# A change to a kernel

A Trainium2 kernel in Tile for eight cores. Each change is traced through the code before it is run; then its result is given, and at the end why.

## The inputs

From the reference program:

~~~python
kernel_name = 'mk_perceiver_d1_seqx_r4_47c91e'
~~~

The reference program's inputs, by name, type and shape, before any split over the cores:

~~~text
x: bfloat16 [64, 32, 512]
ctx_1024: bfloat16 [64, 257, 256]
L0_xattn_Wq: bfloat16 [512, 2048]
L0_xattn_Wk: bfloat16 [256, 2048]
L0_xattn_Wv: bfloat16 [256, 2048]
L0_xattn_Wo: bfloat16 [2048, 512]
L0_xattn_gq: bfloat16 [128]
L0_xattn_gk: bfloat16 [128]
L0_attn_key: bfloat16 [2, 512, 512]
L0_attn_value: bfloat16 [2, 512, 512]
L0_attn_Wqkv: bfloat16 [1536, 512]
L0_attn_Wproj: bfloat16 [512, 512]
L0_attn_bproj: bfloat16 [512]
L0_ffn_gate_w: bfloat16 [8, 512]
L0_ffn_gate_b: bfloat16 [8]
L0_ffn_bias: bfloat16 [8]
L0_ffn_w1: bfloat16 [8, 352, 512]
L0_ffn_b1: bfloat16 [8, 352]
L0_ffn_w2: bfloat16 [8, 512, 352]
L0_ffn_b2: bfloat16 [8, 512]
~~~

## The kernel

This version passes the check below.

~~~python
import concourse.bass as bass
from concourse import mybir
from concourse.masks import make_identity
from concourse.kernels.custom_comms.mesh import (
    tile_mesh_allgather_device,
    tile_mesh_alltoall_device,
)
F32 = mybir.dt.float32
BF = mybir.dt.bfloat16
I32 = mybir.dt.int32
AF = mybir.ActivationFunctionType
OP = mybir.AluOpType
AX = mybir.AxisListType
ET = mybir.EngineType
GROUPS = [list(range(8))]
BIG = 3.0e38
def input_shard_spec():
    return {}
def kernel(tc, ins, outs):
    nc = tc.nc
    P = 128
    NB, SQ, T, C, D, H = 8, 32, 257, 256, 512, 16
    EPS = 1e-5
    x, ctx = ins["x"], ins["ctx_1024"]
    out = outs[0]
    ORDERED = {ET.PE, ET.Activation, ET.DVE, ET.SP, ET.Pool}
    with (
        tc.sbuf_pool(name="const", bufs=1) as cpool,
        tc.sbuf_pool(name="wts", bufs=1) as wpool,
        tc.sbuf_pool(name="act", bufs=1) as apool,
        tc.sbuf_pool(name="work", bufs=2) as work,
        tc.sbuf_pool(name="small", bufs=5) as small,
        tc.psum_pool(name="psk", bufs=3) as psk,
        tc.psum_pool(name="psm", bufs=2) as psm,
        tc.manual_schedule(engines=ORDERED),
    ):
        wk = wpool.tile([P, 2, 2048], BF, name="wk", tag="s8")
        wq = wpool.tile([P, 4, 2048], BF, name="wq", tag="s1")
        qs = wpool.tile([P, H, 256], BF, name="qs", tag="s2b")
        sqq = wpool.tile([P, NB, H, SQ], BF, name="sqq", tag="s2c")
        wpp = wpool.tile([P, 2, 4, 512], BF, name="wpp", tag="s2a")
        wpn = apool.tile([P, 4, 512], BF, name="wpn", tag="oT")
        wp = wpool.tile([P, 2, 4, 4, P], BF, name="wp")
        ctxn = wpool.tile([P, NB, 2, C], BF, name="ctxn", tag="cn")
        ctx3 = wpool.tile([P, NB, C], BF, name="ctx3")
        wv = wpool.tile([P, 2, 2048], BF, name="wv")
        xs = apool.tile([P, 2, D], BF, name="xs")
        sm = cpool.tile([16, 896], BF, name="sm")
        smT = cpool.tile([P, 7, 16], BF, name="smT")
        gcol = cpool.tile([P, 2], BF, name="gcol")
        ident = cpool.tile([P, P], BF, name="ident")
        ones = cpool.tile([P, 32], BF, name="ones")
        bp = wpool.tile([P, D], BF, name="bp")
        b2p = wpool.tile([P, D], BF, name="b2p")
        gb = wpool.tile([P, 2, 8], BF, name="gb")
        gbs = wpool.tile([P, 8], F32, name="gbs")
        gqk = cpool.tile([P, 1], F32, name="gqk")
        def bases(eng):
            pid = eng.partition_id()
            par = pid // 4
            quad = pid % 4
            return [par * 16 + quad * 4, quad * 4 - par * 16 + 17]
        ctxf = ctx[:, :, :].rearrange("b t c -> (b t) c")
        ctxr = ctx[:, :, :].rearrange("(i r) t c -> r i t c", r=32)
        xf_ = x[:, :, :].rearrange("b q d -> (b q) d")
        def pos(b):
            t, p = b // 4, b % 4
            i = p // 2 if t == 0 else 1 - p // 2
            return t, p, i, p % 2
        OFF = [0] * 4 + [15] * 4
        ctxTt = {}
        def load_ctxT(b):
            t, p, i, cl = pos(b)
            ctxTt[b] = wpool.tile([P, 2, 272], BF, name="ctxT", bufs=4)
            r0 = (base[cl] + (32 * i + 2 * t)) * T - OFF[b]
            nc.sync.dma_start_transpose(out=ctxTt[b][:], in_=ctxf[bass.ds(r0, 272), :])
        def cT(b, cc):
            return ctxTt[b][:, cc, OFF[b] : OFF[b] + T]
        def load_xs(b, eng, bs):
            t, p, i, cl = pos(b)
            r0 = (bs[cl] + (32 * i + 2 * t)) * SQ
            eng.dma_start(out=xs[32 * p : 32 * p + 32, t, :], in_=xf_[bass.ds(r0, 32), :])
        def sidx(b):
            t, p, i, cl = pos(b)
            return 4 * t + 2 * i + cl
        def load_ctxn(t):
            for b in range(4 * t, 4 * t + 4):
                t, p, i, cl = pos(b)
                nc.sync.dma_start(
                    out=ctxn[:, b, :, :],
                    in_=ctxr[bass.ds(base[cl] + 2 * t, 1), i, 0:256, :].rearrange("o (k p) c -> p (o k) c", p=P),
                )
            for cl in range(2):
                nc.sync.dma_start(
                    out=ctx3[0:1, 4 * t : 4 * t + 4, :].rearrange("p (i l) c -> p l i c", l=2)[:, cl],
                    in_=ctxr[bass.ds(base[cl] + 2 * t, 1), :, 256, :],
                )
        wkv = ins["L0_xattn_Wk"][:, :].rearrange("(k p) n -> p k n", p=P)
        wqv = ins["L0_xattn_Wq"][:, :].rearrange("(k p) n -> p k n", p=P)
        def load_wk(eng, j):
            eng.dma_start(out=wk[:, :, 512 * j : 512 * j + 512], in_=wkv[:, :, 512 * j : 512 * j + 512])
        load_wk(nc.scalar, 0)
        nc.scalar.preload_act_table_set("natural_log_exp_and_others")
        base = bases(nc.sync)
        load_ctxT(0)
        for j in range(1, 4):
            load_wk(nc.sync, j)
        for b in range(2):
            load_xs(b, nc.sync, base)
        load_ctxT(1)
        make_identity(nc, ident[:])
        pbase = bases(nc.gpsimd)
        for b in (4, 5, 6, 7, 2, 3):
            load_xs(b, nc.gpsimd, pbase)
        nc.vector.memset(sm[:], 0.0)
        nc.vector.memset(ones[:], 1.0)
        eps_t = cpool.tile([P, 1], F32, name="eps")
        nc.vector.memset(eps_t[:], EPS)
        for i, nm_ in enumerate(("L0_xattn_gq", "L0_xattn_gk")):
            nc.scalar.dma_start(out=gcol[:, i : i + 1], in_=ins[nm_][:].unsqueeze(1))
        def LSM():
            nc.sync.dma_start(out=sm[0:8, 0:512], in_=ins["L0_ffn_gate_w"][:, :])
            nc.sync.dma_start(out=sm[0:8, 512:768], in_=ins["L0_ffn_b1"][:, 0:256])
            nc.sync.dma_start(out=sm[0:8, 768:896], in_=ins["L0_ffn_b1"][:, 224:352])
        def LSMT():
            nc.sync.dma_start_transpose(out=smT[:], in_=sm[:])
        for j in range(4):
            nc.sync.dma_start(out=wq[:, :, 512 * j : 512 * j + 512], in_=wqv[:, :, 512 * j : 512 * j + 512])
        load_ctxT(2)
        load_ctxT(3)
        nc.sync.dma_start(
            out=wpn[:], in_=ins["L0_attn_Wproj"][:, :].rearrange("(a p) n -> p a n", p=P)
        )
        NPB = 2
        pbuf = [apool.tile([P, 4, 384], BF, name=f"pbuf{i}") for i in range(NPB)]
        for i in range(NPB):
            nc.vector.memset(pbuf[i][:, :, 256:384], 0.0)
        nc.vector.memset(b2p[:], 0.0)
        nc.vector.memset(ctx3[:], 0.0)
        def MS():
            for t in range(2):
                nc.gpsimd.memset(a2i[t][:], 0.0)
            nc.gpsimd.memset(combp[:], 0.0)
        warm = psm.tile([P, P], F32, name="warm", tag="m")
        for _ in range(30):
            nc.tensor.matmul(warm[:], lhsT=ident[:], rhs=ident[:], start=True, stop=True)
        sqt, rkt, mnt, smt = {}, {}, {}, {}
        st = {}
        def rsqrt(v, eng):
            y = small.tile([P, 1], F32, name="nry")
            if eng == "act":
                nc.scalar.activation(out=y[:], in_=v, func=AF.Ln, bias=eps_t[:], scale=1.0)
                nc.scalar.activation(out=y[:], in_=y[:], func=AF.Exp, scale=-0.5)
                return y
            a = small.tile([P, 1], F32, name="nra")
            n = small.tile([P, 1], F32, name="nrn")
            t = small.tile([P, 1], F32, name="nrt")
            nc.vector.tensor_scalar(out=a[:], in0=v, scalar1=EPS, scalar2=None, op0=OP.add)
            nc.vector.tensor_scalar(
                out=t[:].bitcast(I32), in0=a[:].bitcast(I32), scalar1=1, scalar2=None,
                op0=OP.logical_shift_right,
            )
            nc.vector.tensor_scalar(out=n[:], in0=a[:], scalar1=-0.5, scalar2=None, op0=OP.mult)
            nc.vector.tensor_scalar(
                out=y[:].bitcast(I32), in0=t[:].bitcast(I32), scalar1=-1.0, scalar2=float(0x5F3759DF),
                op0=OP.mult, op1=OP.add,
            )
            for _ in range(2):
                nc.vector.scalar_tensor_tensor(
                    out=t[:], in0=y[:], scalar=n[:], in1=y[:], op0=OP.mult, op1=OP.mult
                )
                nc.vector.scalar_tensor_tensor(
                    out=y[:], in0=t[:], scalar=1.5, in1=y[:], op0=OP.add, op1=OP.mult
                )
            return y
        def transpose_half(dst, src, eng):
            tp = psm.tile([P, 4, P], BF, name="tp", tag="m")
            for k in range(4):
                nc.tensor.transpose(tp[:, k, :], src[:, k * P : (k + 1) * P], ident[:])
            if eng == "act":
                nc.scalar.copy(out=dst, in_=tp[:])
            else:
                nc.vector.tensor_copy(out=dst, in_=tp[:])
        kbt = {}
        def K(b, hp):
            if hp == 0:
                kbt[b] = apool.tile([P, H, T], BF, name=f"kb{b}", tag=f"kb{b % 3}")
            if hp % 2 == 0:
                sqt[b, hp // 2] = work.tile([P, 4, T], BF, name="sq", bufs=4)
            sq = sqt[b, hp // 2]
            kp = psk.tile([P, 2, 512], F32, name="kp", tag="k")
            for i in range(2):
                h = 2 * hp + i
                for cc in range(2):
                    nc.tensor.matmul(
                        kp[:, i, 0:T], lhsT=wk[:, cc, h * P : (h + 1) * P], rhs=cT(b, cc),
                        start=(cc == 0), stop=(cc == 1),
                    )
            kd = kbt[b][:, 2 * hp : 2 * hp + 2, :]
            if hp in ((0, 4) if b < 7 else (0, 3, 4)):
                nc.vector.tensor_copy(out=kd, in_=kp[:, :, 0:T])
            else:
                nc.scalar.copy(out=kd, in_=kp[:, :, 0:T])
            dst = sq[:, 2 * (hp % 2) : 2 * (hp % 2) + 2, :]
            eng = nc.gpsimd if hp % 2 == 0 and not (b == NB - 1 and hp == 6) else nc.vector
            eng.tensor_tensor(out=dst, in0=kd, in1=kd, op=OP.mult)
        def S(b, gp):
            ss = psk.tile([P, 2, 512], F32, name="ss", tag="k")
            for i in range(2):
                sq = sqt.pop((b, 2 * gp + i))
                for j in range(4):
                    nc.tensor.matmul(
                        ss[32 * j : 32 * j + 32, i, 0:T], lhsT=ones[:, 0:32], rhs=sq[:, j, :],
                        start=True, stop=True, tile_position=(0, 32 * j),
                    )
            rk = work.tile([P, 2, T], F32, name="rk", bufs=5)
            nc.scalar.activation(out=rk[:], in_=ss[:, :, 0:T], func=AF.Ln, bias=eps_t[:], scale=1.0 / 128.0)
            st["rk", b, gp] = rk
            for i in range(2):
                rkt[b, 2 * gp + i] = rk[:, i, :]
        def S2(b, gp):
            rk = st["rk", b, gp]
            nc.scalar.activation(out=rk[:], in_=rk[:], func=AF.Exp, scale=-0.5)
        def Cc(b, g):
            if b == NB - 1:
                if g % 2 == 0:
                    st["sp7"] = psk.tile([P, 2, 512], F32, name="sp7", tag="k")
                sp = st["sp7"][:, g % 2, :]
            else:
                sp = psm.tile([P, 512], F32, name="sp", tag="m")[:]
            for j in range(4):
                h = 4 * g + j
                nc.tensor.matmul(
                    sp[32 * j : 32 * j + 32, 0:T], lhsT=qs[:, h, b * SQ : (b + 1) * SQ], rhs=kbt[b][:, h, :],
                    start=True, stop=True, tile_position=(0, 32 * j),
                )
            if g == 0:
                mnt[b] = small.tile([P, 4], F32, name="mn", bufs=4)
                smt[b] = small.tile([P, 4], F32, name="sme", bufs=4)
            st["sp", b, g] = sp
            if b < NB - 1:
                Cr(b, g)
        def Cr(b, g):
            sp = st["sp", b, g]
            rk = rkt[b, g]
            nc.vector.tensor_tensor_reduce(
                out=rk, in0=sp[:, 0:T], in1=rk, scale=rq[:, b * 4 + g : b * 4 + g + 1], scalar=-BIG,
                op0=OP.mult, op1=OP.max, accum_out=mnt[b][:, g : g + 1],
            )
            if g % 2 == 1 or b == NB - 1:
                m2 = mnt[b][:, g - 1 : g + 1] if b < NB - 1 else mnt[b][:, g : g + 1]
                nc.vector.tensor_scalar(out=m2, in0=m2, scalar1=-1.0, scalar2=None, op0=OP.mult)
        def E(b, g):
            rk = rkt.pop((b, g))
            pb_ = pbuf[b % NPB]
            nc.scalar.activation(
                out=pb_[:, g, 0:T], in_=rk, func=AF.Exp, bias=mnt[b][:, g : g + 1], scale=1.0,
                accum_out=smt[b][:, g : g + 1],
            )
        def F(b, g2):
            pb_ = pbuf[b % NPB]
            s2 = smt[b][:, 2 * g2 : 2 * g2 + 2]
            nc.vector.reciprocal(out=s2, in_=s2)
            for g in (2 * g2, 2 * g2 + 1):
                nc.vector.tensor_scalar(
                    out=pb_[:, g, 0:258], in0=pb_[:, g, 0:258], scalar1=smt[b][:, g : g + 1], scalar2=None,
                    op0=OP.mult,
                )
        pTt, avTt = {}, {}
        def Tr(b, parts=(0, 1, 2, 3)):
            if b not in pTt:
                pTt[b] = work.tile([P, 12, P], BF, name="pT")
            lo, hi = parts[0], parts[-1] + 1
            nc.sync.dma_start_transpose(
                out=pTt[b][:, 3 * lo : 3 * hi, :], in_=pbuf[b % NPB][:, lo:hi, :].rearrange("p g t -> p (g t)")
            )
        def TrP(g2):
            if g2 == 0:
                pTt[7] = work.tile([P, 12, P], BF, name="pT")
                st["tpP"] = psk.tile([P, 16, P], BF, name="tpP", tag="k")
            tpP = st["tpP"]
            for i in range(6):
                g, c = 2 * g2 + i // 3, i % 3
                nc.tensor.transpose(
                    tpP[:, 8 * g2 + i, :], pbuf[7 % NPB][:, g, c * P : (c + 1) * P], ident[:]
                )
        def TrPe(g2):
            tpP = st["tpP"]
            cp = nc.vector.tensor_copy if g2 == 0 else nc.scalar.copy
            cp(out=pTt[7][:, 6 * g2 : 6 * g2 + 6, :], in_=tpP[:, 8 * g2 : 8 * g2 + 6, :])
        def V(b, cc):
            if b % 4 == 0 and cc == 0:
                avTt[b // 4] = apool.tile([P, 2, H, P], BF, name="avT")
            avT = avTt[b // 4]
            pTv = pTt[b][:].rearrange("p (g c) n -> p g c n", c=3)
            if b == NB - 1:
                if cc == 0:
                    st["avp"] = psk.tile([P, 2, 512], F32, name="avp7", tag="k")
                ap_ = st["avp"][:, cc, :]
            else:
                ap_ = psm.tile([P, 512], F32, name="avp", tag="m")[:]
            for ch in range(3):
                lw = ctxn[:, b, ch, cc * P : (cc + 1) * P] if ch < 2 else ctx3[:, sidx(b), cc * P : (cc + 1) * P]
                nc.tensor.matmul(
                    ap_.rearrange("p (g n) -> p g n", g=4), lhsT=lw, rhs=pTv[:, :, ch, :],
                    start=(ch == 0), stop=(ch == 2),
                )
            st["avq", b, cc] = ap_
            if b < 5:
                Ve(b, cc)
        def Ve(b, cc):
            avT, ap_ = avTt[b // 4], st["avq", b, cc]
            cp = nc.scalar.copy if b == NB - 1 and cc == 0 else nc.vector.tensor_copy
            cp(
                out=avT[:, cc, :, (b % 4) * SQ : (b % 4 + 1) * SQ],
                in_=ap_.rearrange("p (h q) -> p h q", h=H),
            )
        xT = work.tile([P, 4, 256], BF, name="xT", tag="t2", bufs=3)
        rq = apool.tile([P, 32], F32, name="rq")
        def LN1(t):
            st_ = small.tile([P, 6], F32, name="lnst")
            nc.vector.bn_stats(out=st_[:], in_=xs[:, t, :])
            mv = small.tile([P, 2], F32, name="lnmv")
            nc.vector.bn_aggr(out=mv[:], in_=st_[:])
            st["mv1", t] = mv
        def LN1b(t):
            mv = st["mv1", t]
            rs = rsqrt(mv[:, 1:2], "act")
            xn = work.tile([P, D], BF, name="xn", tag="t1", bufs=5)
            nc.vector.tensor_scalar(
                out=xn[:], in0=xs[:, t, :], scalar1=mv[:, 0:1], scalar2=rs[:], op0=OP.subtract, op1=OP.mult
            )
            st["ln1", t] = xn
        def LT1(t):
            transpose_half(xT[:, :, t * P : (t + 1) * P], st["ln1", t], "dve")
        def GQK():
            nc.vector.tensor_scalar(
                out=gqk[:], in0=gcol[:, 0:1], scalar1=float(128.0**-0.5), scalar2=None, op0=OP.mult
            )
            nc.vector.tensor_tensor(out=gqk[:], in0=gqk[:], in1=gcol[:, 1:2], op=OP.mult)
        def Q(hp):
            qp_ = psm.tile([P, 2, 256], F32, name="qps", tag="m")
            for i in range(2):
                h = 2 * hp + i
                for k in range(4):
                    nc.tensor.matmul(
                        qp_[:, i, :], lhsT=wq[:, k, h * P : (h + 1) * P], rhs=xT[:, k, :],
                        start=(k == 0), stop=(k == 3),
                    )
            nc.scalar.copy(out=qs[:, 2 * hp : 2 * hp + 2, :], in_=qp_[:])
            src = qs[:, 2 * hp : 2 * hp + 2, :].rearrange("p h (b q) -> p h b q", b=NB)
            nc.vector.tensor_tensor(
                out=sqq[:, :, 2 * hp : 2 * hp + 2, :].rearrange("p b h q -> p h b q"),
                in0=src, in1=src, op=OP.mult,
            )
            nc.vector.tensor_scalar(
                out=qs[:, 2 * hp : 2 * hp + 2, :], in0=qs[:, 2 * hp : 2 * hp + 2, :], scalar1=gqk[:],
                scalar2=None, op0=OP.mult,
            )
        def RQ():
            rqp = psm.tile([P, 32], F32, name="rqp", tag="m")
            for b in range(NB):
                for g in range(4):
                    nc.tensor.matmul(
                        rqp[:, b * 4 + g : b * 4 + g + 1], lhsT=sqq[:, b, 4 * g : 4 * g + 4, :],
                        rhs=ones[:, 0:1], start=True, stop=True,
                    )
            nc.scalar.activation(out=rq[:], in_=rqp[:], func=AF.Ln, bias=eps_t[:], scale=1.0 / 128.0)
            nc.scalar.activation(out=rq[:], in_=rq[:], func=AF.Exp, scale=-0.5)
        x1 = apool.tile([P, 2, D], F32, name="x1")
        x2 = apool.tile([P, 2, D], F32, name="x2")
        a2i = [apool.tile([P, 8, P], BF, name=f"a2i{t}") for t in range(2)]
        wts = {}
        def WV(hf, h4):
            if h4 == 0:
                st["oT", hf] = apool.tile([P, H, P], BF, name="oT")
            oT, avT = st["oT", hf], avTt[hf]
            op_ = psm.tile([P, 4, P], F32, name="op", tag="m")
            for i in range(4):
                h = 4 * h4 + i
                for cc in range(2):
                    nc.tensor.matmul(
                        op_[:, i, :], lhsT=wv[:, cc, h * P : (h + 1) * P], rhs=avT[:, cc, h, :],
                        start=(cc == 0), stop=(cc == 1),
                    )
            if hf == 0:
                nc.vector.tensor_copy(out=oT[:, 4 * h4 : 4 * h4 + 4, :], in_=op_[:])
            else:
                nc.scalar.copy(out=oT[:, 4 * h4 : 4 * h4 + 4, :], in_=op_[:])
        def WO(hf, h4):
            if h4 == 0:
                st["xo", hf] = psk.tile([P, 2, 512], F32, name="xo", tag="k")[:, 0, :]
            xo, wo = st["xo", hf], wts["wo"]
            for h in range(4 * h4, 4 * h4 + 4):
                nc.tensor.matmul(xo, lhsT=st["oT", hf][:, h, :], rhs=wo[:, h, :], start=(h == 0), stop=(h == 15))
        def X1(hf):
            nc.vector.tensor_tensor(out=x1[:, hf, :], in0=st["xo", hf], in1=xs[:, hf, :], op=OP.add)
        def X1s(hf):
            st_ = small.tile([P, 6], F32, name="lnst")
            nc.vector.bn_stats(out=st_[:], in_=x1[:, hf, :])
            mv = small.tile([P, 2], F32, name="lnmv")
            nc.vector.bn_aggr(out=mv[:], in_=st_[:])
            st["mv2", hf] = mv
        def X1b(hf):
            mv = st["mv2", hf]
            rs = rsqrt(mv[:, 1:2], "act")
            xn = work.tile([P, D], BF, name="xn", tag="t1", bufs=5)
            nc.vector.tensor_scalar(
                out=xn[:], in0=x1[:, hf, :], scalar1=mv[:, 0:1], scalar2=rs[:], op0=OP.subtract, op1=OP.mult
            )
            st["xn", hf] = xn
        def TR2(hf):
            xT2 = work.tile([P, 4, P], BF, name="xT2", tag="t1", bufs=5)
            transpose_half(xT2[:], st["xn", hf], "act")
            st["xT2", hf] = xT2
        def QK(hf, w):
            if w == 0:
                st["qkT", hf] = work.tile([P, 2, 4, P], BF, name="qkT", tag="t2", bufs=3)
            qkT, xT2 = st["qkT", hf], st["xT2", hf]
            if hf == 0:
                if w == 0:
                    st["qkp"] = psk.tile([P, 2, 4, P], F32, name="qkp", tag="k")
                qkp = st["qkp"][:, w]
            else:
                qkp = psm.tile([P, 4, P], F32, name="qkp", tag="m")[:]
            for g in range(4):
                for k in range(4):
                    nc.tensor.matmul(
                        qkp[:, g, :], lhsT=wts["wqkv"][:, g, w, k, :], rhs=xT2[:, k, :],
                        start=(k == 0), stop=(k == 3),
                    )
            st["qkp", hf, w] = qkp
            if hf == 1:
                QKe(hf, w)
        def QKe(hf, w):
            nc.scalar.copy(out=st["qkT", hf][:, w, :, :], in_=st["qkp", hf, w])
        def VV(hf):
            vp = psm.tile([P, 512], F32, name="vp", tag="m")
            for k in range(4):
                nc.tensor.matmul(
                    vp[:].rearrange("p (g n) -> p g n", g=4), lhsT=st["xT2", hf][:, k, :], rhs=wts["wqkv"][:, :, 2, k, :],
                    start=(k == 0), stop=(k == 3),
                )
            vs = work.tile([P, H, SQ], BF, name="vs", tag="t1", bufs=5)
            nc.scalar.copy(out=vs[:], in_=vp[:].rearrange("p (h n) -> p h n", h=H))
            st["vs", hf] = vs
        def SA(hf, i2):
            qkT = st["qkT", hf]
            if i2 == 0:
                st["e", hf] = work.tile([P, 4, 4, 32], F32, name="e", tag="t2", bufs=3)
            e = st["e", hf]
            sa = psk.tile([P, 2, 512], F32, name="sa", tag="k")
            for g in range(4):
                for ii in range(2):
                    i = 2 * i2 + ii
                    for b4 in range(4):
                        nc.tensor.matmul(
                            sa[32 * b4 : 32 * b4 + 32, ii, 32 * g : 32 * g + 32],
                            lhsT=qkT[32 * i : 32 * i + 32, 0, g, 32 * b4 : 32 * b4 + 32],
                            rhs=qkT[32 * i : 32 * i + 32, 1, g, 32 * b4 : 32 * b4 + 32],
                            start=True, stop=True, tile_position=(32 * i, 32 * b4),
                        )
            sav = sa[:, :, 0:128].rearrange("p i (g k) -> p i g k", g=4)
            amx = small.tile([P, 2, 4], F32, name="amx")
            nc.vector.tensor_reduce(out=amx[:], in_=sav, axis=AX.X, op=OP.max)
            nc.vector.tensor_tensor(
                out=e[:, 2 * i2 : 2 * i2 + 2, :, :], in0=sav,
                in1=amx[:].unsqueeze(3).to_broadcast([P, 2, 4, 32]), op=OP.subtract,
            )
        def SM(hf):
            e = st["e", hf]
            pa = work.tile([P, 4, 4, 32], F32, name="pa", tag="t2", bufs=3)
            asm = small.tile([P, 16], F32, name="asm")
            pan = work.tile([P, 16, 32], BF, name="pan", tag="t1", bufs=5)
            paT = work.tile([P, 16, 32], BF, name="paT", tag="t1", bufs=5)
            for i2 in range(2):
                sl = slice(2 * i2, 2 * i2 + 2)
                nc.scalar.activation(out=pa[:, sl], in_=e[:, sl], func=AF.Exp, scale=float(32.0**-0.5))
            if hf == 1:
                nc.scalar.preload_act_table_set("silu_and_others")
            st["pa", hf], st["asm", hf], st["pan", hf], st["paT", hf] = pa, asm, pan, paT
        def SMn(hf):
            pa, asm, pan, paT = st["pa", hf], st["asm", hf], st["pan", hf], st["paT", hf]
            for i2 in range(2):
                sl = slice(8 * i2, 8 * i2 + 8)
                pv = pa[:].rearrange("p i g k -> p (i g) k")[:, sl, :]
                nc.vector.tensor_reduce(out=asm[:, sl], in_=pv, axis=AX.X, op=OP.add)
                nc.vector.reciprocal(out=asm[:, sl], in_=asm[:, sl])
                nc.vector.tensor_tensor(
                    out=pan[:, sl, :], in0=pv, in1=asm[:, sl].unsqueeze(2).to_broadcast([P, 8, 32]), op=OP.mult
                )
                nc.vector.transpose(
                    out=paT[:, sl, :].rearrange("p a q -> p (a q)"),
                    in_=pan[:, sl, :].rearrange("p a q -> p (a q)"),
                )
        def AV(hf):
            ca = psk.tile([P, 2, 512], F32, name="ca", tag="k")
            for h in sorted(range(H), key=lambda h: h % 4):
                for p in range(4):
                    t_, p_, i, cl = pos(4 * hf + p)
                    pt = 2 * cl + i
                    hc = h ^ 2 if hf == 1 else h
                    nc.tensor.matmul(
                        ca[32 * pt : 32 * pt + 32, 0, 32 * hc : 32 * hc + 32],
                        lhsT=st["vs", hf][32 * p : 32 * p + 32, h, :],
                        rhs=st["paT", hf][32 * p : 32 * p + 32, (h % 4) * 4 + h // 4, :],
                        start=True, stop=True, tile_position=(32 * p, 32 * pt),
                    )
            for cl in range(2):
                for k1 in range(2):
                    src = ca[64 * cl : 64 * cl + 64, 0, :].rearrange("p (m k c q) -> p m k c q", m=4, k=2, c=2)[
                        :, :, :, k1, :
                    ]
                    dst = a2i[hf][64 * cl : 64 * cl + 64, :, :].rearrange(
                        "p (s m) (k c q) -> p m s k c q", s=2, k=2, c=2
                    )[:, :, cl ^ k1, :, k1, :]
                    if k1 == 0 or hf == 0:
                        nc.vector.tensor_copy(out=dst, in_=src)
                    else:
                        nc.scalar.copy(out=dst, in_=src)
        w1f = ins["L0_ffn_w1"][:, :, :].rearrange("e h d -> (e h) d")
        w2f = ins["L0_ffn_w2"][:, :, :].rearrange("e d h -> (e d) h")
        wov = ins["L0_xattn_Wo"][:, :].rearrange("(k p) n -> p k n", p=P)
        def LW1(s):
            tg = {2: "kb2", 3: "kb0"}.get(s, f"w1T{s}")
            t = (apool if s > 1 else wpool).tile([P, 4, 704], BF, name=f"w1T{s}", tag=tg)
            wts["w1", s] = t
            nc.sync.dma_start_transpose(out=t[:], in_=w1f[704 * s : 704 * s + 704, :])
        def LW2(c, s):
            if s == 0:
                wts["w2", c] = wpool.tile([P, 4096], BF, name=f"w2T{c}", tag=("s2a", "s2c", "s8")[c])
            c0 = (0, 128, 224)[c]
            t = wts["w2", c]
            nc.sync.dma_start_transpose(
                out=t[:, 2048 * s : 2048 * s + 2048].unsqueeze(1), in_=w2f[2048 * s : 2048 * s + 2048, c0 : c0 + P]
            )
        def LWO(k):
            if k == 0:
                wts["wo"] = wpool.tile([P, H, D], BF, name="wo", tag="s1")
            nc.sync.dma_start(out=wts["wo"][:, 4 * k : 4 * k + 4, :], in_=wov[:, 4 * k : 4 * k + 4, :])
        def LQKV():
            wqn = wpool.tile([P, 12, 512], BF, name="wqn", tag="s1")
            src = ins["L0_attn_Wqkv"][:, :].rearrange("(g hh c n) d -> hh c n g d", g=4, hh=4, c=3)
            dst = wqn[:].rearrange("p (g c) d -> p c g d", g=4)
            for hh in range(4):
                for c in range(3):
                    nc.sync.dma_start(out=dst[32 * hh : 32 * hh + 32, c, :, :], in_=src[hh, c])
            wts["wqn"] = wqn
        def LQKV2():
            wqkv = wpool.tile([P, 4, 3, 4, P], BF, name="wqkv")
            for i in range(2):
                nc.sync.dma_start_transpose(
                    out=wqkv[:, 2 * i : 2 * i + 2].rearrange("p g c k n -> p (g c k) n"),
                    in_=wts["wqn"][:, 6 * i : 6 * i + 6, :].rearrange("p a d -> p (a d)"),
                )
            wts["wqkv"] = wqkv
        def LWP(s_, a):
            if True:
                if True:
                    for cl in range(2):
                        xx = (cl + s_) % 2
                        nc.gpsimd.tensor_copy(
                            out=wpp[:, s_, a, :].rearrange("p (m c i n) -> p c m i n", m=4, c=2, i=2)[:, cl],
                            in_=wpn[:, a, :].rearrange("p (i x m n) -> p x m i n", i=2, x=2, m=4)[:, xx],
                        )
        def LWP2():
            for s_ in range(2):
                nc.sync.dma_start_transpose(
                    out=wp[:, s_].rearrange("p a m n -> p (a m) n"),
                    in_=wpp[:, s_].rearrange("p a n -> p (a n)"),
                )
        def LB():
            nc.sync.dma_start(out=bp[:], in_=ins["L0_attn_bproj"][:].partition_broadcast(P))
            nc.sync.dma_start(out=b2p[0:8, :], in_=ins["L0_ffn_b2"][:, :])
            nc.sync.dma_start(out=gb[:, 0, :], in_=ins["L0_ffn_gate_b"][:].partition_broadcast(P))
            nc.sync.dma_start(out=gb[:, 1, :], in_=ins["L0_ffn_bias"][:].partition_broadcast(P))
        def GB():
            nc.vector.tensor_tensor(out=gbs[:], in0=gb[:, 0, :], in1=gb[:, 1, :], op=OP.add)
        def LWV():
            nc.sync.dma_start(out=wv[:], in_=ins["L0_xattn_Wv"][:, :].rearrange("(k p) n -> p k n", p=P))
        b1f = cpool.tile([P, 3, 8], F32, name="b1f")
        def B1():
            nc.vector.tensor_copy(out=b1f[:], in_=smT[:, 4:7, 0:8])
        def BP(hf):
            nc.gpsimd.tensor_tensor(
                out=x2[64:128, 1 - hf, :], in0=x1[64:128, hf, :], in1=bp[64:128, :], op=OP.add
            )
            nc.gpsimd.tensor_tensor(out=x2[0:64, hf, :], in0=x1[0:64, hf, :], in1=bp[0:64, :], op=OP.add)
        guard = cpool.tile([P, 1], BF, name="guard")
        def A2A(o):
            if o == 0:
                for src in (pTt[6][:, 0, 0:1], wts["w1", 3][:, 0, 0:1], wts["w2", 2][:, 4095:4096]):
                    nc.gpsimd.tensor_copy(out=guard[:], in_=src)
            if o == 0:
                lt = apool.tile([P, 4096], BF, name="late0", tag="kb1")
            else:
                lt = wpool.tile([P, 4096], BF, name="late1", tag="s2b")
            st["a2o", o] = lt[:, 0:1024].rearrange("p (r t) -> p r t", r=8)
            st["cb", o] = lt[:, 1024:2048].rearrange("p (e t) -> p e t", e=8)
            st["fin", o] = lt[:, 2048:2560]
            st["xT3", o] = lt[:, 2560:3072].rearrange("p (k t) -> p k t", k=4)
            st["xL3", o] = lt[:, 3072:3584].rearrange("p (k t) -> p k t", k=4)
            tile_mesh_alltoall_device(tc, st["a2o", o], a2i[o][:], replica_groups=GROUPS)
        combp = apool.tile([P, 2, P], BF, name="combp")
        combT = apool.tile([P, 2, P], BF, name="combT")
        def PJ(o):
            xo = psm.tile([P, 512], F32, name="xp", tag="m")
            for r in range(8):
                nc.tensor.matmul(
                    xo[:].rearrange("p (a n) -> p a n", a=4), lhsT=st["a2o", o][:, r, :],
                    rhs=wp[:, r // 4, :, r % 4, :], start=(r == 0), stop=(r == 7),
                )
            st["xp", o] = xo
        def X2(o):
            nc.vector.tensor_tensor(out=x2[:, o, :], in0=st["xp", o][:], in1=x2[:, o, :], op=OP.add)
        def LN3(o):
            src = x2[:, o, :]
            st_ = small.tile([P, 6], F32, name="lnst")
            nc.vector.bn_stats(out=st_[:], in_=src)
            mv = small.tile([P, 2], F32, name="lnmv")
            nc.vector.bn_aggr(out=mv[:], in_=st_[:])
            rs = rsqrt(mv[:, 1:2], "act" if o == 0 else "dve")
            nm = small.tile([P, 1], F32, name="lnnm")
            nc.vector.tensor_scalar(
                out=nm[:], in0=mv[:, 0:1], scalar1=rs[:], scalar2=-1.0, op0=OP.mult, op1=OP.mult
            )
            st["ln3", o] = (mv, rs, nm)
        def LN3b(o):
            src = x2[:, o, :]
            mv, rs, nm = st["ln3", o]
            xh = work.tile([P, D], BF, name="xh", tag="t1", bufs=5)
            nc.scalar.activation(out=xh[:], in_=src, func=AF.Identity, bias=nm[:], scale=rs[:])
            xf = work.tile([P, D], F32, name="xf", tag="t2", bufs=3)
            nc.vector.tensor_scalar(
                out=xf[:], in0=src, scalar1=mv[:, 0:1], scalar2=rs[:], op0=OP.subtract, op1=OP.mult
            )
            st["xh", o], st["xf", o] = xh, xf
        def XL3(o):
            xl = work.tile([P, D], BF, name="xl", tag="t1", bufs=5)
            nc.vector.tensor_tensor(out=xl[:], in0=st["xf", o][:], in1=st["xh", o][:], op=OP.subtract)
            st["xl", o] = xl
        def TR3(o):
            transpose_half(st["xT3", o], st["xh", o], "act")
        def TR3b(o):
            transpose_half(st["xL3", o], st["xl", o], "dve")
        def GT(o):
            gp = psm.tile([P, 8], F32, name="gp", tag="m")
            for k in range(8):
                src = st["xT3", o] if k < 4 else st["xL3", o]
                nc.tensor.matmul(
                    gp[:], lhsT=src[:, k % 4, :], rhs=smT[:, k % 4, 0:8], start=(k == 0), stop=(k == 7)
                )
            gs = small.tile([P, 8], F32, name="gs")
            nc.vector.tensor_tensor(out=gs[:], in0=gp[:], in1=gbs[:], op=OP.add)
            m8 = small.tile([P, 8], F32, name="m8")
            nc.vector.max(out=m8[:], in_=gs[:])
            nm1 = small.tile([P, 1], F32, name="nm1")
            ge = small.tile([P, 8], F32, name="ge")
            nc.vector.tensor_scalar(
                out=nm1[:], in0=m8[:, 0:1], scalar1=m8[:, 1:2], scalar2=-0.5, op0=OP.add, op1=OP.mult
            )
            msk = small.tile([P, 8], F32, name="msk")
            nc.vector.tensor_scalar(
                out=msk[:], in0=gs[:], scalar1=m8[:, 1:2], scalar2=0.5, op0=OP.is_ge, op1=OP.mult
            )
            st["ge", o], st["msk", o], st["gs", o], st["nm1", o] = ge, msk, gs, nm1
        def GTt(o):
            nc.scalar.activation(
                out=st["ge", o][:], in_=st["gs", o][:], func=AF.Tanh, bias=st["nm1", o][:], scale=1.0
            )
        def GT2(o):
            nc.vector.scalar_tensor_tensor(
                out=combp[:, o, 0:8], in0=st["ge", o][:], scalar=1.0, in1=st["msk", o][:],
                op0=OP.add, op1=OP.mult,
            )
        def CB(o):
            ct = psm.tile([P, P], BF, name="ct", tag="m")
            nc.tensor.transpose(ct[:], combp[:, o, :], ident[:])
            nc.scalar.copy(out=combT[:, o, :], in_=ct[:])
            for e4 in range(2):
                cbp = psm.tile([P, 4, P], F32, name="cbp", tag="m")
                for i in range(4):
                    ee = 4 * e4 + i
                    nc.tensor.matmul(
                        cbp[:, i, :], lhsT=combp[:, o, ee : ee + 1].to_broadcast([P, P]), rhs=ident[:],
                        start=True, stop=True,
                    )
                dst = st["cb", o][:, 4 * e4 : 4 * e4 + 4, :]
                if e4 == 0:
                    nc.vector.tensor_copy(out=dst, in_=cbp[:])
                else:
                    nc.scalar.copy(out=dst, in_=cbp[:])
        hms = []
        hsl = []
        def FB(o):
            st["yy", o] = psk.tile([P, 2, 512], F32, name=f"y{o}", tag="k")
            st["y", o] = st["yy", o][:, 0, :]
            cs = slice(0, D) if o == 0 else slice(0, D // 2)
            nc.tensor.matmul(st["y", o][:, cs], lhsT=combT[:, o, :], rhs=b2p[:, cs], start=True, stop=False)
        def FZ(o, ee, eng="dve"):
            zp = psk.tile([P, 3, P], F32, name="zp", tag="k")
            if ee == 0:
                st["hma", o] = wpool.tile([P, 8, 3, P], BF, name=f"hma{o}", tag=("s1", "cn")[o])
            hs = st["hma", o][:, ee]
            for hc, off in enumerate((0, 128, 224)):
                c0_ = (ee % 2) * 352 + off
                for k in range(4):
                    nc.tensor.matmul(
                        zp[:, hc, :], lhsT=wts["w1", ee // 2][:, k, c0_ : c0_ + P], rhs=st["xT3", o][:, k, :],
                        start=(k == 0), stop=(k == 3),
                    )
            for hc in range(3):
                nc.scalar.activation(
                    out=hs[:, hc, :], in_=zp[:, hc, :], func=AF.Silu, bias=b1f[:, hc, ee : ee + 1], scale=1.0
                )
            hsl.append((o, hs, ee, eng))
        def FM():
            o, hs, ee, eng = hsl.pop(0)
            (nc.vector if eng == "dve" else nc.gpsimd).tensor_tensor(
                out=hs, in0=hs, in1=st["cb", o][:, ee, :].unsqueeze(1).to_broadcast([P, 3, P]), op=OP.mult
            )
            hms.append((o, hs, ee))
        def FYc(o, hm, ee, cs):
            for hc in range(3):
                kk = 96 if hc == 1 else P
                nc.tensor.matmul(
                    st["y", o][:, cs], lhsT=hm[0:kk, hc, :],
                    rhs=wts["w2", hc][0:kk, ee * D + cs.start : ee * D + cs.stop],
                    start=False, stop=(ee == 7 and hc == 2),
                )
        def FY():
            o, hm, ee = hms.pop(0)
            FYc(o, hm, ee, slice(0, D) if o == 0 else slice(0, D // 2))
        def FF(o, n, eng="dve"):
            FZ(o, n, eng)
            FM()
            if len(hms) > 1:
                FY()
        def FL():
            while hms:
                FY()
        def FL2():
            cs = slice(D // 2, D)
            st["y", 1] = st["yy", 1][:, 1, :]
            nc.tensor.matmul(st["y", 1][:, cs], lhsT=combT[:, 1, :], rhs=b2p[:, cs], start=True, stop=False)
            for ee in range(8):
                FYc(1, st["hma", 1][:, ee], ee, slice(D // 2, D))
        def FE(o, c0_=0, c1_=D):
            nc.vector.tensor_tensor(
                out=st["fin", o][:, c0_:c1_], in0=st["y", o][:, c0_:c1_], in1=x2[:, o, c0_:c1_], op=OP.add
            )
        outw = out[:, :, :].rearrange("(jm e) q d -> e q jm d", e=4)
        outv = out[:, :, :].rearrange("(j m e) q d -> j e q m d", j=4, e=4)
        def OUT(o, c0_=0, c1_=D):
            w = c1_ - c0_
            if o == 0:
                every = apool.tile([P, 8, w], BF, name="every0", tag="avT")
            else:
                every = wpool.tile([P, 8, w], BF, name=f"every1_{c0_}", tag="s1" if c0_ == 0 else "wv")
            tile_mesh_allgather_device(
                tc, every[:], st["fin", o][:, c0_:c1_], "R p f -> S p R f", replica_groups=GROUPS
            )
            ev_ = every[:].rearrange("p (s m) d -> p s m d", s=2)
            n = 0
            for k2 in range(2):
                e = 2 * k2 if o == 0 else 2 * (1 - k2)
                eng = nc.sync if k2 == 0 or o == 0 else nc.scalar
                eng.dma_start(
                    out=outw[e][:, 8 * o : 8 * o + 8, c0_:c1_], in_=every[64 * k2 : 64 * k2 + 32, :, :]
                )
            for s_ in range(2):
                for k2 in range(2):
                    for k1 in (1,):
                        j = (k1 + s_) % 2 + 2 * o
                        e = (2 * k2 if o == 0 else 2 * (1 - k2)) + k1
                        blk = 32 * (2 * k2 + k1)
                        eng = nc.sync if (n % 2 == 0 or o == 0) else nc.scalar
                        eng.dma_start(out=outv[j, e][:, :, c0_:c1_], in_=ev_[blk : blk + 32, s_, :, :])
                        n += 1
        ev = {}
        def at(t, fn, *a):
            ev.setdefault(t, []).append((fn, a))
        kb = [8 * b for b in range(NB)]
        QB = 9
        c0 = QB + 10
        cslot = []
        for b in range(NB):
            for g2 in range(2):
                t = kb[b] + ((10, 14) if b < 5 else (9, 12) if b == 5 else (8, 11.5))[g2]
                lo = c0 if not cslot else cslot[-1] + 2
                cslot.append(max(t, lo))
        tr = [cslot[2 * b + 1] + 4 for b in range(NB)]
        at(0.5, LN1, 1)
        at(2.5, LN1b, 1)
        at(2.05, LN1, 0)
        at(3.6, LN1b, 0)
        at(5.1, LT1, 1)
        at(6.2, LT1, 0)
        at(12, MS)
        at(8.6, GQK)
        at(10, LSM)
        at(17.6, LSMT)
        at(24, B1)
        at(0, load_ctxn, 0)
        at(0, LWV)
        at(0, load_ctxn, 1)
        at(0, LW1, 0)
        at(0, LW1, 1)
        for i in range(8):
            at(9.5 + i, LWP, i // 4, i % 4)
        at(10, load_ctxT, 4)
        at(28.3, LQKV)
        at(34.5, LQKV2)
        at(36, LB)
        at(17, load_ctxT, 5)
        at(17.5, LWP2)
        at(26, load_ctxT, 6)
        at(34, load_ctxT, 7)
        at(52, GB)
        for b in range(NB):
            for hp in range(8):
                at(kb[b] + hp, K, b, hp)
        for hp in range(8):
            at(QB + hp, Q, hp)
        at(QB + 9, RQ)
        for b in range(NB):
            for g2, so in enumerate((6, 10 if b < 5 else 9 if b < 7 else 8)):
                at(kb[b] + so + (1.3 if b + g2 == 0 else 0), S, b, g2)
                at(kb[b] + so + (2 if b + g2 == 0 else 1 if b < 7 or g2 == 0 else 0.4), S2, b, g2)
            for g in range(4):
                cs = cslot[2 * b + g // 2]
                if b == NB - 1:
                    at(64.1 if g < 2 else 64.5, Cc, b, g)
                    at(64.55, Cr, b, g)
                    at(64.6 if g < 2 else 64.72, E, b, g)
                    if g % 2 == 1:
                        at((64.7, 64.73)[g // 2], F, b, g // 2)
                        at((64.75, 64.752)[g // 2], TrP, g // 2)
                    continue
                at(cs + 0.01, Cc, b, g)
                at(cs + (2 + g % 2 if b < 6 else 1.2 + 0.6 * (g % 2)), E, b, g)
                if g % 2 == 1:
                    at(cs + (3.5 if b < 6 else 2.2), F, b, g // 2)
            if b < NB - 1:
                at(tr[b], Tr, b)
        tr[6], tr[7] = 61.8, 66
        vt = [tr[b] + 6 for b in range(NB)]
        vt[0], vt[1], vt[3], vt[4], vt[5] = 32, 36, 47.3, 55.2, 62.1
        vt[6], vt[7] = 64.59, 67
        for b in range(NB):
            at(vt[b], V, b, 0)
            at(vt[b] + (1 if b < 4 else 0.005), V, b, 1)
        for k in range(4):
            at(42.3, LWO, k)
        at(tr[4] + 0.3, LW2, 0, 0)
        at(tr[4] + 0.3, LW2, 0, 1)
        at(53, LW1, 2)
        at(tr[5] + 0.3, LW2, 1, 0)
        at(tr[5] + 0.3, LW2, 1, 1)
        at(60.2, LW1, 3)
        at(65.9, LW2, 2, 0)
        at(65.9, LW2, 2, 1)
        for h4 in range(4):
            at((50.3, 53.3, 53.6, 54.3)[h4], WV, 0, h4)
            at((52.5, 54.4, 55.1, 55.8)[h4], WO, 0, h4)
        at(56.8, X1, 0)
        at(60.4, X1s, 0)
        at(60.5, BP, 0)
        at(62, X1b, 0)
        at(64.58, TR2, 0)
        at(64.753, TrPe, 0)
        at(64.753, TrPe, 1)
        at(64.756, QKe, 0, 0)
        at(64.756, QKe, 0, 1)
        at(63.5, Ve, 5, 0)
        at(63.5, Ve, 5, 1)
        at(67.006, Ve, 7, 0)
        at(67.007, Ve, 7, 1)
        at(64.6, QK, 0, 0)
        at(64.754, QK, 0, 1)
        at(64.9, Ve, 6, 0)
        at(64.9, Ve, 6, 1)
        at(67.02, VV, 0)
        at(67.1, SA, 0, 0)
        at(67.1, SA, 0, 1)
        at(68.3, SM, 0)
        at(68.3, SMn, 0)
        h1 = 68
        for h4 in range(4):
            at(h1 + h4, WV, 1, h4)
            at(h1 + h4 + 1.5, WO, 1, h4)
        at(h1 + 2.7, AV, 0)
        at(h1 + 3.3, A2A, 0)
        FMn = lambda n: [(FM,)] * n
        FYn = lambda n: [(FY,)] * n
        seq = [
            (X1, 1), (X1s, 1), (BP, 1), (PJ, 0), (X1b, 1), (X2, 0), (TR2, 1), (LN3, 0), (QK, 1, 0), (QK, 1, 1), (LN3b, 0), (VV, 1),
            (XL3, 0), (SA, 1, 0), (SA, 1, 1), (TR3, 0), (SM, 1), (TR3b, 0), (FZ, 0, 0), (SMn, 1), (FZ, 0, 1), (GT, 0),
            (FZ, 0, 2), (FZ, 0, 3), (GTt, 0), (AV, 1), (A2A, 1), (GT2, 0), (FZ, 0, 4), (FZ, 0, 5), (CB, 0), *FMn(3),
            (FZ, 0, 6), *FMn(3), (PJ, 1), (FZ, 0, 7), (X2, 1), (FB, 0), *FYn(3), (LN3, 1), *FYn(1), (LN3b, 1),
            *FYn(1), (TR3, 1), (XL3, 1), *FMn(2), *FYn(1), (TR3b, 1), (FZ, 1, 0), (GT, 1), (GTt, 1), (FZ, 1, 1), (GT2, 1), *FYn(1),
            (CB, 1), (FZ, 1, 2), *FMn(3), *FYn(1), (FE, 0), (OUT, 0), (FZ, 1, 3), (FB, 1), *FMn(1), (FZ, 1, 4), *FYn(2),
            *FMn(1), (FZ, 1, 5), *FYn(1), *FMn(1), (FZ, 1, 6), *FYn(1), *FMn(1), (FZ, 1, 7), *FYn(1), *FMn(1), *FYn(3),
            (FE, 1, 0, D // 2), (FL2,), (OUT, 1, 0, D // 2), (FE, 1, D // 2, D), (OUT, 1, D // 2, D),
        ]
        for n, (fn, *a) in enumerate(seq):
            at(h1 + 5.5 + 0.01 * n, fn, *a)
        for t in sorted(ev):
            for fn, a in ev[t]:
                fn(*a)
~~~

## The check

Each version is built for the chip and then run in the instruction-level simulator with its race detector on. The run must end, and the outputs must be finite and agree with the reference within bounds. A version can fail by a data race, a semaphore race, a deadlock, NaN or inf, wrong values, a read of memory that it has not written, or a refusal by the build. The simulator fills memory that was never written with NaN and refuses most reads of bytes that still belong to an earlier tile. Tile gives a tile its slot at its first write; tiles of one tag take their slots in the order in which the code first writes them, while other ready work may be reordered; a deadlock over slots is found when the kernel is built. The race detector takes semaphore waits and drains, with what follows from them, as order. Queue order serves between TensorE's matmuls and transposes, except in the row-tile case below; on another engine it does not order a compute instruction's write after an earlier compute instruction's read, whatever the distance. It also counts as data races, when nothing orders them, two engines on one PSUM bank and 32-partition quadrant, reads included; two matmuls from different row tiles of one tiling mode into one bank and quadrant; and two Pool instructions in which different Q7 cores both read or both write the same 16 partitions, the cores being counted from each operand's start partition. A wait on an engine's compute instruction covers its earlier compute instructions. Most reads of SBUF or PSUM bytes last written under another tensor's name are refused, padding included.

## Change 1, to the kernel above

~~~diff
--- before.py
+++ after.py
@@ -42,7 +42,8 @@
         wpn = apool.tile([P, 4, 512], BF, name="wpn", tag="oT")
         wp = wpool.tile([P, 2, 4, 4, P], BF, name="wp")
         ctxn = wpool.tile([P, NB, 2, C], BF, name="ctxn", tag="cn")
-        ctx3 = wpool.tile([P, NB, C], BF, name="ctx3")
+        ctx3 = wpool.tile([P, C], BF, name="ctx3")
+        c256 = cpool.tile([P, NB, 2], F32, name="c256")
         wv = wpool.tile([P, 2, 2048], BF, name="wv")
         xs = apool.tile([P, 2, D], BF, name="xs")
         sm = cpool.tile([16, 896], BF, name="sm")
@@ -80,9 +81,6 @@
             t, p, i, cl = pos(b)
             r0 = (bs[cl] + (32 * i + 2 * t)) * SQ
             eng.dma_start(out=xs[32 * p : 32 * p + 32, t, :], in_=xf_[bass.ds(r0, 32), :])
-        def sidx(b):
-            t, p, i, cl = pos(b)
-            return 4 * t + 2 * i + cl
         def load_ctxn(t):
             for b in range(4 * t, 4 * t + 4):
                 t, p, i, cl = pos(b)
@@ -90,11 +88,8 @@
                     out=ctxn[:, b, :, :],
                     in_=ctxr[bass.ds(base[cl] + 2 * t, 1), i, 0:256, :].rearrange("o (k p) c -> p (o k) c", p=P),
                 )
-            for cl in range(2):
-                nc.sync.dma_start(
-                    out=ctx3[0:1, 4 * t : 4 * t + 4, :].rearrange("p (i l) c -> p l i c", l=2)[:, cl],
-                    in_=ctxr[bass.ds(base[cl] + 2 * t, 1), :, 256, :],
-                )
+            if t == 1:
+                nc.sync.dma_start(out=ctx3[0:1, :], in_=ctxr[bass.ds(base[1] + 2, 1), 0, 256, :])
         wkv = ins["L0_xattn_Wk"][:, :].rearrange("(k p) n -> p k n", p=P)
         wqv = ins["L0_xattn_Wq"][:, :].rearrange("(k p) n -> p k n", p=P)
         def load_wk(eng, j):
@@ -299,22 +294,35 @@
                 ap_ = st["avp"][:, cc, :]
             else:
                 ap_ = psm.tile([P, 512], F32, name="avp", tag="m")[:]
-            for ch in range(3):
-                lw = ctxn[:, b, ch, cc * P : (cc + 1) * P] if ch < 2 else ctx3[:, sidx(b), cc * P : (cc + 1) * P]
+            nch = 3 if b == NB - 1 else 2
+            for ch in range(nch):
+                lw = ctxn[:, b, ch, cc * P : (cc + 1) * P] if ch < 2 else ctx3[:, cc * P : (cc + 1) * P]
                 nc.tensor.matmul(
                     ap_.rearrange("p (g n) -> p g n", g=4), lhsT=lw, rhs=pTv[:, :, ch, :],
-                    start=(ch == 0), stop=(ch == 2),
+                    start=(ch == 0), stop=(ch == nch - 1),
                 )
             st["avq", b, cc] = ap_
             if b < 5:
                 Ve(b, cc)
         def Ve(b, cc):
             avT, ap_ = avTt[b // 4], st["avq", b, cc]
-            cp = nc.scalar.copy if b == NB - 1 and cc == 0 else nc.vector.tensor_copy
-            cp(
-                out=avT[:, cc, :, (b % 4) * SQ : (b % 4 + 1) * SQ],
-                in_=ap_.rearrange("p (h q) -> p h q", h=H),
-            )
+            dst = avT[:, cc, :, (b % 4) * SQ : (b % 4 + 1) * SQ]
+            src = ap_.rearrange("p (h q) -> p h q", h=H)
+            if b < NB - 1:
+                nc.vector.scalar_tensor_tensor(
+                    out=dst, in0=pbc[b][:].rearrange("p g (j q) -> p (g j) q", q=SQ), scalar=c256[:, b, cc : cc + 1],
+                    in1=src, op0=OP.mult, op1=OP.add,
+                )
+            elif cc == 0:
+                nc.scalar.copy(out=dst, in_=src)
+            else:
+                nc.vector.tensor_copy(out=dst, in_=src)
+        pbc = {}
+        def PB(b):
+            pbc[b] = work.tile([P, 4, P], BF, name="pbc")
+            nc.gpsimd.tensor_copy(out=c256[:, b, :], in_=ctxTt[b][:, :, OFF[b] + 256])
+            row = pTt[b][0:1].rearrange("p (g c) n -> p g c n", c=3)[:, :, 2, :]
+            nc.sync.dma_start(out=pbc[b][:], in_=row.to_broadcast([P, 4, P]))
         xT = work.tile([P, 4, 256], BF, name="xT", tag="t2", bufs=3)
         rq = apool.tile([P, 32], F32, name="rq")
         def LN1(t):
@@ -786,7 +794,7 @@
         cslot = []
         for b in range(NB):
             for g2 in range(2):
-                t = kb[b] + ((10, 14) if b < 5 else (9, 12) if b == 5 else (8, 11.5))[g2]
+                t = kb[b] + ((10, 14) if b < 5 else (9, 12) if b == 5 else (8, 10.9))[g2]
                 lo = c0 if not cslot else cslot[-1] + 2
                 cslot.append(max(t, lo))
         tr = [cslot[2 * b + 1] + 4 for b in range(NB)]
@@ -794,8 +802,8 @@
         at(2.5, LN1b, 1)
         at(2.05, LN1, 0)
         at(3.6, LN1b, 0)
-        at(5.1, LT1, 1)
-        at(6.2, LT1, 0)
+        at(8.2, LT1, 1)
+        at(8.5, LT1, 0)
         at(12, MS)
         at(8.6, GQK)
         at(10, LSM)
@@ -847,6 +855,8 @@
         vt = [tr[b] + 6 for b in range(NB)]
         vt[0], vt[1], vt[3], vt[4], vt[5] = 32, 36, 47.3, 55.2, 62.1
         vt[6], vt[7] = 64.59, 67
+        for b in range(NB - 1):
+            at(tr[b] + 2.6, PB, b)
         for b in range(NB):
             at(vt[b], V, b, 0)
             at(vt[b] + (1 if b < 4 else 0.005), V, b, 1)
~~~

### Trace

1. Hunks in order.
- `ctx3` shrinks from [P, NB, C] to [P, C]; a new F32 tile `c256` [P, 8, 2] goes in `cpool`.
- `sidx` is removed.
- `load_ctxn` loads one row 256, only for t == 1, using base[1] + 2 and i = 0.
- `V` runs two matmuls per bank for b < 7 and three for b = 7.
- `Ve` for b < 7 becomes `scalar_tensor_tensor` over `pbc[b]`, `c256` and PSUM.
- `PB(b)` is new: a Pool copy from `ctxTt[b]` into `c256`, then an SP DMA of `pTt[b]` partition 0 into `pbc` (tag pbc, `work`, 2 slots).
- The later `cslot` entry for b ≥ 6 moves from 11.5 to 10.9.
- `LT1` moves from 5.1/6.2 to 8.2/8.5.
- `PB(b)` is placed at `tr[b] + 2.6` for b = 0..6.

2. `ctx3`: is the loaded row the one that b = 7 needs? `pos(7)`: t = 1, p = 3, i = 1 - 3 // 2 = 0, cl = 1. The DMA takes `base[1] + 2` and i = 0, row 256, which agrees. The other partitions hold zero from `nc.vector.memset(ctx3[:], 0.0)`, traced before `load_ctxn`, so chunk 2 contracts over one live row.

3. `V`: for b < 7, nch = 2, so ch 0 has start and ch 1 has stop; for b = 7, ch 2 has stop. Each group opens with start in its own slot. The missing term is the outer product of context row 256 and the probability at t = 256, which `Ve` adds.

4. `Ve` operands: `pbc` viewed as (g j) q is [P, 16, 32]; `src` is [P, 16, 32] F32 in PSUM; `dst` is [P, 16, 32]. VectorE may take at most one PSUM tensor input, as the Trainium skill states, and only `src` is one. The scalar `c256[:, b, cc : cc + 1]` is a [P, 1] operand. These operands are legal.

5. `PB` indices: OFF is 0 or 15, so the column is 256 or 271, inside 272. The transposed layout puts channel cc*128 + p on partition p, slot cc, matching `avT`'s channel rows. In `pTt`, chunk 2 of group g at partition 0 is t = 256. The source broadcast repeats a source only, which the Trainium skill permits for a DMA. Pool touches SBUF only.

6. Space: `ctx3` drops 4096 to 512 bytes per partition; `pbc` adds 2 × 1024 and `c256` adds 64. The net falls.

7. `LT1` at 8.2 and 8.5 still precedes `Q` at 9 and follows `LN1b` at 3.6. It reads `xn` tiles of tag t1 with 5 slots and no other user so early. That closes it.

8. Who may still own the `ctxT` slots that `PB` reads? `ctxTt[b] = wpool.tile([P, 2, 272], BF, name="ctxT", bufs=4)` has four slots for eight tiles. Loads 0 to 3 fill them in the preamble; `at(10, load_ctxT, 4)` makes the fifth first write. It needs the slot of tile 0, whose release depends on every accessor. Before the change the last was `K(0, 7)` at 7. Now the last is `PB(0)`.

9. When is `PB(0)`? c0 = 19; cslot[0] = max(10, 19) = 19, cslot[1] = max(14, 21) = 21, tr[0] = 25, so `PB(0)` is at 27.6. Thus the load issued on SP at 10 waits for a Pool copy issued at 27.6. `tc.manual_schedule(engines=ORDERED)` names PE, Activation, DVE, SP and Pool, so each keeps code order.

10. Could that wait simply be long rather than circular? Follow SP behind the load: `at(17.6, LSMT)` issues `nc.sync.dma_start_transpose(out=smT[:], ...)`, behind `load_ctxT(4)`. `at(24, B1)` on DVE reads `smT[:, 4:7, 0:8]`, so B1 waits for LSMT. At 24 the list `ev[24]` holds B1 before `K(3, 0)`, since the `at` for B1 is called earlier. `K(3, 0)` with hp = 0 copies `kd` by `nc.vector.tensor_copy`, behind B1 on DVE. Its square is on `nc.gpsimd`, as hp % 2 == 0, and needs `kd`. `PB(0)`'s Pool copy at 27.6 is behind that square on Pool.

11. The ring is therefore: `load_ctxT(4)` (SP, 10) → release of tile 0 → `PB(0)` copy (Pool, 27.6) → square of `K(3, 0)` (Pool, 24) → `kd` copy (DVE, 24) → `B1` (DVE, 24) → `LSMT` (SP, 17.6) → `load_ctxT(4)` on SP. No member can go first. Is `smT` perhaps written elsewhere? The only writer is LSMT, so the ring stands.

12. A second ring exists: `load_ctxT(5)` at 17 waits for `PB(1)`. cslot[2], cslot[3] = 23, 25, tr[1] = 29, so `PB(1)` is at 31.6. `Tr(0)` (SP, 25) sits behind that load. `E(2, 0)` (Act, cslot[4] + 2 = 29) rewrites `pbuf[0]` and needs `Tr(0)`'s read done. `K(3, 6)` at 30 copies `kd` on Act behind it, its Pool square follows, and `PB(1)` is behind that square. This closes on itself too.

13. Later places: `PB(6)` at 64.4 precedes `Ve(6)` at 64.9; `PB(4)` at 52.6 precedes `Ve(4)` inside `V` at 55.2. `pbc` with two slots has `PB(2)` (cslot[5] = 29, tr[2] = 33, so 35.6) after `Ve(0, 1)` at 33. These orders are sound. The moved `cslot` for b = 6 only shifts work within the order.

14. Weighing: the arithmetic and operands agree, so values would likely be right if the program ran. The late read of `ctxTt[b]` outlives the placing of the load that reuses its slot, and fixed engine orders make this circular on every schedule. The forecast is that slot allocation cannot proceed past `load_ctxT(4)` and the build reports a deadlock.

Verdict before the run: it deadlocks (chance of passing: 4 in 100).

### Result

The version deadlocked.

~~~text
concourse.bass_interp.DeadlockException: Deadlock detected!
Tile ctxT_378 (needed by I-379, InstDmaTransposeAnt from kernel.py::77) is waiting for a slot of tag 'ctxT' (without tag= or offset=, a tile's tag is its name) of pool 'wts' (bufs=4); all of that tag's slots are held by ctxT_143, ctxT_150, ctxT_174, ctxT_176.
Tile sp_795 (needed by I-796, InstMatmult from kernel.py::228) is waiting for a slot of tag 'm' of pool 'psm' (bufs=2); all of that tag's slots are held by sp_748, sp_754.
If the tiles on a line above must be live at the same time, raise bufs= for their tag or give some of them another tag.
Core 0, ins I-560, InstDmaTransposeAnt from kernel.py::77 deadlocked waiting for instruction I-379, InstDmaTransposeAnt from kernel.py::77 to start in instruction I-560
Core 0, ins I-568, InstDmaTransposeAnt from kernel.py::576 deadlocked waiting for instruction I-560, InstDmaTransposeAnt from kernel.py::77 to start in instruction I-568
Core 0, ins I-569, InstDmaTransposeAnt from kernel.py::576 deadlocked waiting for instruction I-568, InstDmaTransposeAnt from kernel.py::576 to start in instruction I-569
Core 0, ins I-570, InstDmaTransposeAnt from kernel.py::121 deadlocked waiting for instruction I-569, InstDmaTransposeAnt from kernel.py::576 to start in instruction I-570
Core 0, ins I-724, InstTensorCopy from kernel.py::591 deadlocked waiting for instruction I-570, InstDmaTransposeAnt from kernel.py::121 to complete in instruction I-724
Core 0, ins I-732, InstTensorCopy from kernel.py::196 deadlocked waiting for instruction I-724, InstTensorCopy from kernel.py::591 to start in instruction I-732
Core 0, ins I-733, InstTensorTensor from kernel.py::201 deadlocked waiting for instruction I-732, InstTensorCopy from kernel.py::196 to complete in instruction I-733
Core 0, ins I-735, InstReciprocal from kernel.py::258 deadlocked waiting for instruction I-732, InstTensorCopy from kernel.py::196 to start in instruction I-735
[cut]
~~~

## Trying a fix

Steps 8 to 11 found this: `ctxT_378`, needed by I-379, is the tile of `load_ctxT(4)`; I-570 is `LSMT`, I-724 `B1`, I-732 the `kd` copy. The `c256` read must precede each slot's reuse; moving it alone also opens step 12's ring and keeps four slots.

~~~diff
--- before.py
+++ after.py
@@ -319,7 +319,8 @@
                 nc.vector.tensor_copy(out=dst, in_=src)
         pbc = {}
+        def CP(b):
+            nc.gpsimd.tensor_copy(out=c256[:, b, :], in_=ctxTt[b][:, :, OFF[b] + 256])
         def PB(b):
             pbc[b] = work.tile([P, 4, P], BF, name="pbc")
-            nc.gpsimd.tensor_copy(out=c256[:, b, :], in_=ctxTt[b][:, :, OFF[b] + 256])
             row = pTt[b][0:1].rearrange("p (g c) n -> p g c n", c=3)[:, :, 2, :]
             nc.sync.dma_start(out=pbc[b][:], in_=row.to_broadcast([P, 4, P]))
@@ -857,4 +858,5 @@
         vt[6], vt[7] = 64.59, 67
         for b in range(NB - 1):
+            at(kb[b] + 7.05, CP, b)
             at(tr[b] + 2.6, PB, b)
         for b in range(NB):
~~~

`CP(0)` to `CP(3)` stand at 7.05, 15.05, 23.05 and 31.05, before the reusing loads at 10, 17, 26 and 34, so each slot is freed by earlier code. `c256` has its own columns per b, and no space is added. The `pbc` and `pT` reuses also follow their last readers. What remains is what the deadlock hid: the DMA that broadcasts partition 0 of `pTt`, and the numerical result of the new `Ve`. Both look sound. Chance of passing: 82 in 100.

The patched version was refused by the build.

~~~text
AssertionError: AP partition dimension must have nonzero step
ant_traceback:   File "test.py", line 546, in test_kernel
_ret = kernel(tc, ins, outs)
File "kernel.py", line 922, in kernel
fn(*a)
File "kernel.py", line 326, in PB
nc.sync.dma_start(out=pbc[b][:], in_=row.to_broadcast([P, 4, P]))
I-814:  SP DMACopy wait:S[DMAHW5_88]>=80 out=[sym_ap(pbc_813)] in=[sym_ap(pT_748)] queue=qSPDynamicHW mode=Copy oob_is_err=True cce_op=AluOpType.bypass single_packet=False ant_dge_precooked=False  update:S[DMAHW7_88]+=16 layer=timed_kernel
~~~

### A second try, on top of the first

The deadlock is gone; a fault that it hid now shows. The build stops in `PB`, called from `fn(*a)`, at I-814: out is `pbc_813`, in is `pT_748`, and the text is "AP partition dimension must have nonzero step". `row` is partition 0 of `pTt[b]` alone, and `row.to_broadcast([P, 4, P])` repeats it over 128 partitions, a partition step of 0 on an SBUF source. Step 5 took the broadcast for permitted. A repair must put that row on all partitions without such a step. A matmul can: `ident[:, 0:1].to_broadcast([P, P])` repeats along the free dimension, as `CB` does with `combp`, and is 1 only on partition 0, so each output partition gets row 0 of chunk 2. One copy then fills `pbc`. One matmul per b replaces the two removed; `Ve` keeps the outer product.

~~~diff
--- before.py
+++ after.py
@@ -323,6 +323,10 @@
         def PB(b):
             pbc[b] = work.tile([P, 4, P], BF, name="pbc")
-            row = pTt[b][0:1].rearrange("p (g c) n -> p g c n", c=3)[:, :, 2, :]
-            nc.sync.dma_start(out=pbc[b][:], in_=row.to_broadcast([P, 4, P]))
+            pv = pTt[b][:].rearrange("p (g c) n -> p g c n", c=3)
+            pbp = psm.tile([P, 4, P], F32, name="pbp", tag="m")
+            nc.tensor.matmul(
+                pbp[:], lhsT=ident[:, 0:1].to_broadcast([P, P]), rhs=pv[:, :, 2, :], start=True, stop=True
+            )
+            nc.scalar.copy(out=pbc[b][:], in_=pbp[:])
         xT = work.tile([P, 4, 256], BF, name="xT", tag="t2", bufs=3)
         rq = apool.tile([P, 32], F32, name="rq")
~~~

The operand forms already occur in `CB` and `V`. Partitions 1 to 127 of chunk 2 come from the zeroed `pbuf` padding, so the sum is exactly row 0. `pbp` fills one bank and shares tag `m`; at every `PB` the earlier `m` tiles have their last reads behind them in the code, `V(5)` being held only from 62.1 to 63.5. The risk is `Ve`, whose `scalar_tensor_tensor` may be built here for the first time, and another hidden fault. Chance of passing: 85 in 100.

The patched version passed the check.

The run confirms in the simulator, not on a chip, that the early `CP` read and the on-chip broadcast together build and give right values. It cures both faults. It gives up part of the change: for b < 7 TensorE again handles the row at t = 256, by one matmul per b, and ScalarE makes a copy. The second patch was not tested without the first. The first try's "Both look sound" was false for the DMA.

## Why change 1 failed

Two rules decide the case. Tile frees a slot only after the last access to its tile, and `manual_schedule` keeps the engines in code order, so a load must not wait for a reader that its own engine's later work holds up. Before the change the last reader of tile 0 was `K(0, 7)` at 7, ahead of the load at 10.

The printed message ends before the link from the Pool square to tile 0. The code gives it, as step 10 says: the copy at 27.6 follows the square of `K(3, 0)` at 24 and is the last access to tile 0. The `sp_795` line is likely a consequence.

The second fault lies in the DMA itself. An SBUF source's access pattern may repeat elements along the free dimension, but the build refuses a step of 0 in its partition dimension, as its assertion shows. Before the change no DMA had such a source: `V` read the row on TensorE, and the `partition_broadcast` loads start from DRAM inputs.

On a chip. The build stops while the instructions are being ordered, so no program exists and nothing reaches a chip.

The trace in hindsight. Steps 8 to 11 decided the first result, and the printed chain matches them; they pass over I-560, I-568 and I-569, which stand between the load and `LSMT` on SP. The second ring of step 12 recounts correctly; the patched version lacks it, since `CP(1)` at 15.05 precedes `load_ctxT(5)` at 17.

Step 5 is false in passing "The source broadcast repeats a source only": the repeat there is a partition step of 0, which the build refused. Step 14's view that the operands agree falls with it. The first run could not show this, since it stopped earlier.

Step 13 is false where it says "cslot[5] = 29, tr[2] = 33, so 35.6": 16 + 14 = 30 exceeds 29, so the values are 30, 34 and 36.6. Its conclusion holds, as `Ve(0, 1)` is at 33. Step 3's "in its own slot" is loose for b = 7, where the two groups use the two banks of one `avp7` slot; nothing turns on it.

To carry over. When a change adds a later reader to a tile whose tag has fewer slots than tiles, find the next first write that reuses its slot and follow the fixed engine orders from that write to the new reader. Check also that a broadcast from SBUF repeats along the free dimension, not over partitions.
